# Start-up order of the first tile taken from a small timing model (`plan_start`) for the sync, tensor, scalar and vector queues

A Trainium2 kernel in raw Bass, reviewed for correctness before it was run.

## The reference

~~~python
import numpy as np
import jax
import jax.numpy as jnp
def _softmax(x, axis=-1):
    return jax.nn.softmax(x, axis=axis)
def _gelu(x):
    return jax.nn.gelu(x, approximate=True)
def _silu(x):
    return jax.nn.silu(x)
def _sigmoid(x):
    return jax.nn.sigmoid(x)
def _layernorm(x, axis=-1, eps=1e-05):
    m = jnp.mean(x, axis=axis, keepdims=True)
    v = jnp.var(x, axis=axis, keepdims=True)
    return (x - m) / jnp.sqrt(v + eps)
def _scatter_add(tgt, idx, src, axis=0):
    return tgt.at[idx].add(src)
def _segment_sum(src, seg, n):
    return jax.ops.segment_sum(src, seg, n)
kernel_name = 'mk_dlrm_tower_d1_rec_r8_258692'
def setup_inputs(seed: int=0):
    np.random.seed(seed)
    _w = jnp.asarray
    def _rec_inputs():
        import jax
        import jax.numpy as jnp
        _tk = jax.random.key(seed)
        dense_ctx = jax.random.normal(jax.random.fold_in(_tk, 190), (512, 16), jnp.float32)
        ids = jnp.stack([jax.random.randint(jax.random.fold_in(_tk, 200 + f), (512,), 0, v, jnp.int32) for f, v in enumerate([1000, 1000, 1250, 1250, 12500, 1250, 12500, 125000, 125000, 1250, 1250, 12500, 12500, 1250, 125000, 12500, 1000, 1000, 1000, 12500, 1000, 1250, 1000, 1250, 12500, 12500, 1000, 1250, 1000, 1000, 1000, 1000])], axis=1)
        tbl_0 = 0.05 * jax.random.normal(jax.random.fold_in(_tk, 500 + 0), (1000, 64), jnp.float32)
        tbl_1 = 0.05 * jax.random.normal(jax.random.fold_in(_tk, 500 + 1), (1000, 64), jnp.float32)
        tbl_2 = 0.05 * jax.random.normal(jax.random.fold_in(_tk, 500 + 2), (1250, 64), jnp.float32)
        tbl_3 = 0.05 * jax.random.normal(jax.random.fold_in(_tk, 500 + 3), (1250, 64), jnp.float32)
        tbl_4 = 0.05 * jax.random.normal(jax.random.fold_in(_tk, 500 + 4), (12500, 64), jnp.float32)
        tbl_5 = 0.05 * jax.random.normal(jax.random.fold_in(_tk, 500 + 5), (1250, 64), jnp.float32)
        tbl_6 = 0.05 * jax.random.normal(jax.random.fold_in(_tk, 500 + 6), (12500, 64), jnp.float32)
        tbl_7 = 0.05 * jax.random.normal(jax.random.fold_in(_tk, 500 + 7), (125000, 64), jnp.float32)
        tbl_8 = 0.05 * jax.random.normal(jax.random.fold_in(_tk, 500 + 8), (125000, 64), jnp.float32)
        tbl_9 = 0.05 * jax.random.normal(jax.random.fold_in(_tk, 500 + 9), (1250, 64), jnp.float32)
        tbl_10 = 0.05 * jax.random.normal(jax.random.fold_in(_tk, 500 + 10), (1250, 64), jnp.float32)
        tbl_11 = 0.05 * jax.random.normal(jax.random.fold_in(_tk, 500 + 11), (12500, 64), jnp.float32)
        tbl_12 = 0.05 * jax.random.normal(jax.random.fold_in(_tk, 500 + 12), (12500, 64), jnp.float32)
        tbl_13 = 0.05 * jax.random.normal(jax.random.fold_in(_tk, 500 + 13), (1250, 64), jnp.float32)
        tbl_14 = 0.05 * jax.random.normal(jax.random.fold_in(_tk, 500 + 14), (125000, 64), jnp.float32)
        tbl_15 = 0.05 * jax.random.normal(jax.random.fold_in(_tk, 500 + 15), (12500, 64), jnp.float32)
        tbl_16 = 0.05 * jax.random.normal(jax.random.fold_in(_tk, 500 + 16), (1000, 64), jnp.float32)
        tbl_17 = 0.05 * jax.random.normal(jax.random.fold_in(_tk, 500 + 17), (1000, 64), jnp.float32)
        tbl_18 = 0.05 * jax.random.normal(jax.random.fold_in(_tk, 500 + 18), (1000, 64), jnp.float32)
        tbl_19 = 0.05 * jax.random.normal(jax.random.fold_in(_tk, 500 + 19), (12500, 64), jnp.float32)
        tbl_20 = 0.05 * jax.random.normal(jax.random.fold_in(_tk, 500 + 20), (1000, 64), jnp.float32)
        tbl_21 = 0.05 * jax.random.normal(jax.random.fold_in(_tk, 500 + 21), (1250, 64), jnp.float32)
        tbl_22 = 0.05 * jax.random.normal(jax.random.fold_in(_tk, 500 + 22), (1000, 64), jnp.float32)
        tbl_23 = 0.05 * jax.random.normal(jax.random.fold_in(_tk, 500 + 23), (1250, 64), jnp.float32)
        tbl_24 = 0.05 * jax.random.normal(jax.random.fold_in(_tk, 500 + 24), (12500, 64), jnp.float32)
        tbl_25 = 0.05 * jax.random.normal(jax.random.fold_in(_tk, 500 + 25), (12500, 64), jnp.float32)
        tbl_26 = 0.05 * jax.random.normal(jax.random.fold_in(_tk, 500 + 26), (1000, 64), jnp.float32)
        tbl_27 = 0.05 * jax.random.normal(jax.random.fold_in(_tk, 500 + 27), (1250, 64), jnp.float32)
        tbl_28 = 0.05 * jax.random.normal(jax.random.fold_in(_tk, 500 + 28), (1000, 64), jnp.float32)
        tbl_29 = 0.05 * jax.random.normal(jax.random.fold_in(_tk, 500 + 29), (1000, 64), jnp.float32)
        tbl_30 = 0.05 * jax.random.normal(jax.random.fold_in(_tk, 500 + 30), (1000, 64), jnp.float32)
        tbl_31 = 0.05 * jax.random.normal(jax.random.fold_in(_tk, 500 + 31), (1000, 64), jnp.float32)
        _rk = jax.random.fold_in(_tk, 7)
        W_top1 = 0.0441942 * jax.random.normal(jax.random.fold_in(_tk, 801), (512, 512), jnp.float32)
        W_top2 = 0.0441942 * jax.random.normal(jax.random.fold_in(_tk, 802), (512, 256), jnp.float32)
        W_top3 = 0.0625 * jax.random.normal(jax.random.fold_in(_tk, 803), (256, 1), jnp.float32)
        b_top1 = jnp.zeros((512,), jnp.float32)
        b_top2 = jnp.zeros((256,), jnp.float32)
        return (dense_ctx, ids, tbl_0, tbl_1, tbl_2, tbl_3, tbl_4, tbl_5, tbl_6, tbl_7, tbl_8, tbl_9, tbl_10, tbl_11, tbl_12, tbl_13, tbl_14, tbl_15, tbl_16, tbl_17, tbl_18, tbl_19, tbl_20, tbl_21, tbl_22, tbl_23, tbl_24, tbl_25, tbl_26, tbl_27, tbl_28, tbl_29, tbl_30, tbl_31, W_top1, b_top1, W_top2, b_top2, W_top3)
    dense_ctx, ids, tbl_0, tbl_1, tbl_2, tbl_3, tbl_4, tbl_5, tbl_6, tbl_7, tbl_8, tbl_9, tbl_10, tbl_11, tbl_12, tbl_13, tbl_14, tbl_15, tbl_16, tbl_17, tbl_18, tbl_19, tbl_20, tbl_21, tbl_22, tbl_23, tbl_24, tbl_25, tbl_26, tbl_27, tbl_28, tbl_29, tbl_30, tbl_31, W_top1, b_top1, W_top2, b_top2, W_top3 = _rec_inputs()
    def _L0_rec_setup():
        import jax, jax.numpy as jnp
        import numpy as np
        B = 256
        NUM_FIELDS = 32
        EMBED = 64
        P = NUM_FIELDS * (NUM_FIELDS - 1) // 2
        _ROW, _COL = np.triu_indices(NUM_FIELDS, k=1)
        ROW_IDX = jnp.asarray(_ROW, dtype=jnp.int32)
        COL_IDX = jnp.asarray(_COL, dtype=jnp.int32)
        key = jax.random.key(seed)
        k1, k2 = jax.random.split(key)
        emb_inputs = jax.random.normal(k1, (B, NUM_FIELDS, EMBED), dtype=jnp.float32)
        fan_in = P * EMBED
        fan_out = EMBED
        std = float(np.sqrt(2.0 / (fan_in + fan_out)))
        kernel = jax.random.normal(k2, (EMBED, P, EMBED), dtype=jnp.float32) * std
        return {'emb_inputs': emb_inputs, 'kernel': kernel}
    _L0_rec_all = _L0_rec_setup()
    _L0_rec_in = {k: v for k, v in _L0_rec_all.items() if k in ('kernel',)}
    del _L0_rec_all
    return {'dense_ctx': dense_ctx, 'ids': ids, 'tbl_0': tbl_0, 'tbl_1': tbl_1, 'tbl_2': tbl_2, 'tbl_3': tbl_3, 'tbl_4': tbl_4, 'tbl_5': tbl_5, 'tbl_6': tbl_6, 'tbl_7': tbl_7, 'tbl_8': tbl_8, 'tbl_9': tbl_9, 'tbl_10': tbl_10, 'tbl_11': tbl_11, 'tbl_12': tbl_12, 'tbl_13': tbl_13, 'tbl_14': tbl_14, 'tbl_15': tbl_15, 'tbl_16': tbl_16, 'tbl_17': tbl_17, 'tbl_18': tbl_18, 'tbl_19': tbl_19, 'tbl_20': tbl_20, 'tbl_21': tbl_21, 'tbl_22': tbl_22, 'tbl_23': tbl_23, 'tbl_24': tbl_24, 'tbl_25': tbl_25, 'tbl_26': tbl_26, 'tbl_27': tbl_27, 'tbl_28': tbl_28, 'tbl_29': tbl_29, 'tbl_30': tbl_30, 'tbl_31': tbl_31, 'W_top1': W_top1, 'b_top1': b_top1, 'W_top2': W_top2, 'b_top2': b_top2, 'W_top3': W_top3, 'L0_rec_kernel': _L0_rec_in['kernel']}
def reference(dense_ctx, ids, tbl_0, tbl_1, tbl_2, tbl_3, tbl_4, tbl_5, tbl_6, tbl_7, tbl_8, tbl_9, tbl_10, tbl_11, tbl_12, tbl_13, tbl_14, tbl_15, tbl_16, tbl_17, tbl_18, tbl_19, tbl_20, tbl_21, tbl_22, tbl_23, tbl_24, tbl_25, tbl_26, tbl_27, tbl_28, tbl_29, tbl_30, tbl_31, W_top1, b_top1, W_top2, b_top2, W_top3, L0_rec_kernel):
    import jax
    import jax.numpy as jnp
    def _L0_rec_ref(emb_inputs, kernel):
        import jax, jax.numpy as jnp
        import numpy as np
        B = 256
        NUM_FIELDS = 32
        EMBED = 64
        P = NUM_FIELDS * (NUM_FIELDS - 1) // 2
        _ROW, _COL = np.triu_indices(NUM_FIELDS, k=1)
        ROW_IDX = jnp.asarray(_ROW, dtype=jnp.int32)
        COL_IDX = jnp.asarray(_COL, dtype=jnp.int32)
        p = emb_inputs[:, ROW_IDX]
        q = emb_inputs[:, COL_IDX]
        return jnp.einsum('bne,hne,bnh->bn', p, kernel, q)
    e = jnp.stack([tbl_0[ids[:, 0]], tbl_1[ids[:, 1]], tbl_2[ids[:, 2]], tbl_3[ids[:, 3]], tbl_4[ids[:, 4]], tbl_5[ids[:, 5]], tbl_6[ids[:, 6]], tbl_7[ids[:, 7]], tbl_8[ids[:, 8]], tbl_9[ids[:, 9]], tbl_10[ids[:, 10]], tbl_11[ids[:, 11]], tbl_12[ids[:, 12]], tbl_13[ids[:, 13]], tbl_14[ids[:, 14]], tbl_15[ids[:, 15]], tbl_16[ids[:, 16]], tbl_17[ids[:, 17]], tbl_18[ids[:, 18]], tbl_19[ids[:, 19]], tbl_20[ids[:, 20]], tbl_21[ids[:, 21]], tbl_22[ids[:, 22]], tbl_23[ids[:, 23]], tbl_24[ids[:, 24]], tbl_25[ids[:, 25]], tbl_26[ids[:, 26]], tbl_27[ids[:, 27]], tbl_28[ids[:, 28]], tbl_29[ids[:, 29]], tbl_30[ids[:, 30]], tbl_31[ids[:, 31]]], axis=1)
    z = _L0_rec_ref(e, L0_rec_kernel)
    z = z.reshape(z.shape[0], -1)
    h = jnp.concatenate([z, dense_ctx], axis=1)
    h = jnp.maximum(h @ W_top1 + b_top1, 0.0)
    h = jnp.maximum(h @ W_top2 + b_top2, 0.0)
    y = h @ W_top3
    return y
_drawn_inputs = setup_inputs
def setup_inputs(seed=0):
    import zlib
    import numpy as np
    out = dict(_drawn_inputs(seed))
    spreads = {'b_top1': (0.0, 0.1), 'b_top2': (0.0, 0.1)}
    factors = {'tbl_0': 8.0,
     'tbl_1': 8.0,
     'tbl_2': 8.0,
     'tbl_3': 8.0,
     'tbl_4': 8.0,
     'tbl_5': 8.0,
     'tbl_6': 8.0,
     'tbl_7': 8.0,
     'tbl_8': 8.0,
     'tbl_9': 8.0,
     'tbl_10': 8.0,
     'tbl_11': 8.0,
     'tbl_12': 8.0,
     'tbl_13': 8.0,
     'tbl_14': 8.0,
     'tbl_15': 8.0,
     'tbl_16': 8.0,
     'tbl_17': 8.0,
     'tbl_18': 8.0,
     'tbl_19': 8.0,
     'tbl_20': 8.0,
     'tbl_21': 8.0,
     'tbl_22': 8.0,
     'tbl_23': 8.0,
     'tbl_24': 8.0,
     'tbl_25': 8.0,
     'tbl_26': 8.0,
     'tbl_27': 8.0,
     'tbl_28': 8.0,
     'tbl_29': 8.0,
     'tbl_30': 8.0,
     'tbl_31': 8.0,
     'L0_rec_kernel': 8.0}
    for name, (base, spread) in spreads.items():
        noise = np.random.default_rng([zlib.crc32(name.encode()), seed]).standard_normal(out[name].shape)
        drawn = base * np.exp(spread * noise) if base else spread * noise
        out[name] = jnp.asarray(drawn.astype(out[name].dtype))
    for name, factor in factors.items():
        out[name] = (out[name] * factor).astype(out[name].dtype)
    return out
~~~

## The kernel before

This version passed the check below.

~~~python
from contextlib import ExitStack
import concourse.bass as bass
from concourse import mybir
FP32 = mybir.dt.float32
FP32R = mybir.dt.float32r
INT32 = mybir.dt.int32
ALU = mybir.AluOpType
ACT = mybir.ActivationFunctionType
AX_X = mybir.AxisListType.X
P = 128
FIELDS = 32
EMB = 64
NPAIR = FIELDS * (FIELDS - 1) // 2
GROUP = 4
NGROUP = FIELDS // GROUP
KCOLS = NPAIR * EMB
KCHUNK = 16
CW = KCOLS // KCHUNK
HW = CW // 2
BANK = 512
PIECE = 2 * BANK
SLOTS = 3
PRODS = 6
RAWS = 3
QS = 4
PART = 8
SCALAR_SHARE = [0.25, 0.36, 0.36, 0.36]
V_WEIGHT = [3.0, 3.0, 3.0, 3.0]
T_APART = 3
def pair_column(i, j):
    return j * (j - 1) // 2 + i
def plan_pieces():
    edges = [0, 6] + list(range(16, NPAIR + 1, 16))
    columns = [(i, j) for j in range(FIELDS) for i in range(j)]
    pieces = []
    for lo, hi in zip(edges, edges[1:]):
        runs = []
        for i, j in columns[lo:hi]:
            if runs and runs[-1][0] == j:
                runs[-1][2] = i + 1
            else:
                runs.append([j, i, i + 1])
        pieces.append(runs)
    return pieces
def plan_reductions(pieces, tile, tiles, busy):
    last = tile == tiles - 1
    clock, tensor, pool, taken = 0.0, 0.0, 0.0, -9
    kinds, shares = [], []
    for k, piece in enumerate(pieces):
        w = sum(i1 - i0 for _, i0, i1 in piece)
        a = round(w * SCALAR_SHARE[tile])
        n = w - a
        clock += 0.0667 * w + 0.068 * len(piece) + (0.0 if tile else 0.6)
        tensor = max(tensor, clock - 2.0) + 0.055 * w + (0.25 if tile or last else 0.1)
        pool = max(pool, clock - 1.0) + (0.0 if last else 0.79)
        cost_t, cost_g = 0.11 * n + 0.2, 0.125 * n + 0.5
        options = [(0.068 + 0.0667 * n + V_WEIGHT[tile], "V")]
        if n >= 6 and k not in busy and k - taken >= T_APART:
            options.append((max(tensor, clock) + cost_t - clock, "T"))
        if n >= 6 and not (last and k >= len(pieces) - 4):
            options.append((max(pool, clock) + cost_g - clock, "G"))
        kind = "V" if last and k >= len(pieces) - 2 else min(options)[1]
        if kind == "V":
            clock += 0.068 + 0.0667 * n
        elif kind == "T":
            tensor, taken = max(tensor, clock) + cost_t, k
            clock += 0.068 + 0.0083 * n
        else:
            pool = max(pool, clock) + cost_g
            clock += 0.068 + 0.0083 * n
        kinds.append(kind)
        shares.append(a)
    return kinds, shares
def dlrm_tower(nc, dense, ids, tables, k_raw, w1, b1, w2, b2, w3, ident_in, y_out):
    TILES = ids.shape[1]
    D1 = w1.shape[2]
    D2 = w2.shape[2]
    A1, A2 = w1.shape[1], w2.shape[1]
    M1, M2 = D1 // P, D2 // P
    NDENSE = dense.shape[2]
    TOWER = 4
    TOWER_AT = [4, 9, 14, 19]
    T_LAG = 3
    Q_LAG = 1
    G_LAG = 4
    F_LAG = 3
    NOT_T = [at - T_LAG - d for at in TOWER_AT for d in range(T_APART)]
    pieces = plan_pieces()
    NP = len(pieces)
    plans = [plan_reductions(pieces, t, TILES, NOT_T if t else []) for t in range(TILES)]
    kinds = [plan[0] for plan in plans]
    shares = [plan[1] for plan in plans]
    width = [sum(i1 - i0 for _, i0, i1 in piece) for piece in pieces]
    col0 = [pair_column(piece[0][1], piece[0][0]) for piece in pieces]
    last_piece = [max(k for k in range(NP) if pieces[k][0][0] // GROUP <= g) for g in range(NGROUP)]
    chunk_of = [-(-(col0[k] + width[k]) * EMB // CW) - 1 for k in range(NP)]
    def count(kind, t, k):
        n = sum(kinds[s].count(kind) for s in range(t))
        return n + kinds[t][:k + 1].count(kind)
    assert all(a > 0 for share in shares for a in share)
    rest = [[w - a for w, a in zip(width, share)] for share in shares]
    with ExitStack() as ctx:
        def sb(name, shape, dt=FP32):
            return ctx.enter_context(nc.sbuf_tensor(name, shape, dt))
        def psum(name, shape):
            return ctx.enter_context(nc.psum_tensor(name, shape, FP32))
        def sem(name):
            return ctx.enter_context(nc.semaphore(name))
        ksplit = sb("ksplit", [P, KCOLS], FP32R)
        early = sb("early", [P, max(RAWS * HW, A1 * D1 + A2 * D2)])
        kraw = early[:, 0:RAWS * HW].rearrange("p (s n) -> p s n", s=RAWS)
        w1_sb = early[:, 0:A1 * D1].rearrange("p (a m) -> p a m", a=A1)
        w2_sb = early[:, A1 * D1:A1 * D1 + A2 * D2].rearrange("p (a m) -> p a m", a=A2)
        ids_sb = sb("ids_sb", [P, TILES, FIELDS], INT32)
        emb = sb("emb", [P, 2, FIELDS, EMB])
        twice = sb("twice", [P, 2, GROUP, 2, EMB])
        qhi = sb("qhi", [P, QS, GROUP * P], FP32R)
        qlo = sb("qlo", [P, QS, GROUP * P], FP32R)
        prod = sb("prod", [P, PRODS, PIECE])
        z = sb("z", [P, 2, D1])
        ident = sb("ident", [P, P])
        w3_sb = sb("w3_sb", [P, M2])
        b1_sb = sb("b1_sb", [P, M1])
        b2_sb = sb("b2_sb", [P, M2])
        act_t = sb("act_t", [P, D1])
        h1_t = sb("h1_t", [P, D1])
        y_sb = sb("y_sb", [1, 2, P])
        ps_t = psum("ps_t", [P, SLOTS, PIECE])
        ps_q = psum("ps_q", [P, GROUP * P])
        ps_m = psum("ps_m", [P, BANK])
        ids_in = sem("ids_in")
        ident_sem = sem("ident_sem")
        weights_in = sem("weights_in")
        dense_in = [sem(f"dense_in{b}") for b in range(2)]
        raw_in = [sem(f"raw_in{s}") for s in range(RAWS)]
        emb_in = [[sem(f"emb_in{b}_{g}") for g in range(NGROUP)] for b in range(2)]
        khi_done = sem("khi_done")
        klo_done = sem("klo_done")
        twice_in = [sem(f"twice_in{b}") for b in range(2)]
        turned = sem("turned")
        qhi_done = sem("qhi_done")
        qlo_done = sem("qlo_done")
        pairs_done = sem("pairs_done")
        mult_done = sem("mult_done")
        vsum_done = sem("vsum_done")
        asum_done = sem("asum_done")
        tsum_done = sem("tsum_done")
        gsum_step = sem("gsum_step")
        tfinal_done = sem("tfinal_done")
        gfinal_done = sem("gfinal_done")
        tower_mm = sem("tower_mm")
        tower_act = sem("tower_act")
        y_stored = [sem(f"y_stored{b}") for b in range(2)]
        def side_steps(t, k):
            steps = []
            if t < TILES and k - T_LAG >= 0 and kinds[t][k - T_LAG] == "T":
                steps.append(("T", t, k - T_LAG))
            if t > 0 and k < T_LAG and kinds[t - 1][NP + k - T_LAG] == "T":
                steps.append(("T", t - 1, NP + k - T_LAG))
            if t > 0 and k in TOWER_AT:
                steps.append(("M", t - 1, TOWER_AT.index(k)))
            return steps
        users = [u for t in range(TILES + 1) for k in range(NP if t < TILES else TOWER_AT[-1] + 1)
                 for u in side_steps(t, k)]
        assert len(set(users)) == len(users)
        def wait_ps_m_free(pe, user):
            n = users.index(user)
            if n == 0:
                return
            kind, t, k = users[n - 1]
            if kind == "T":
                pe.wait_ge(tfinal_done, count("T", t, k))
            else:
                pe.wait_ge(tower_act, t * TOWER + k + 1)
        K_AHEAD = 4
        def chunks_at(k):
            if k < 0:
                return range(0, K_AHEAD)
            return range(K_AHEAD + k, K_AHEAD + k + 1) if K_AHEAD + k < KCHUNK else range(0)
        def wait_emb(eng, t, g):
            eng.wait_ge(emb_in[t % 2][g], 16 * GROUP * (t // 2 + 1))
        TURN_AT, LOW_AT = [{} for _ in range(TILES)], [{} for _ in range(TILES)]
        for t in range(TILES):
            at = {1: 0, 2: 1, 3: 2, 4: 5, 5: 8, 6: 13, 7: 19} if t == 0 else {3: 0, 4: 4, 5: 8, 6: 12, 7: 17}
            for g, k in at.items():
                TURN_AT[t][k] = t * NGROUP + g
                lag = Q_LAG if t or g > 2 else 0
                LOW_AT[t][k + lag] = t * NGROUP + g
            if t + 1 < TILES:
                for g, k in {0: 22, 1: 25, 2: 28}.items():
                    TURN_AT[t][k] = LOW_AT[t][k + Q_LAG] = (t + 1) * NGROUP + g
        HALVINGS = (EMB // PART).bit_length() - 1
        block = ctx.enter_context(nc.Block())
        @block.sync
        def _(sp):
            def load_chunk(c):
                if c >= RAWS:
                    sp.wait_ge(klo_done, c - RAWS + 1)
                sp.dma_start(kraw[:, c % RAWS, :], k_raw[c]).then_inc(raw_in[c % RAWS], 16)
            def double_rows(n):
                t, g = divmod(n, NGROUP)
                wait_emb(sp, t, g)
                if n >= 2:
                    sp.wait_ge(turned, n - 1)
                src = emb[:, t % 2, GROUP * g:GROUP * (g + 1), :]
                for copy in range(2):
                    sp.dma_start(twice[:, n % 2, :, copy, :], src).then_inc(twice_in[n % 2], 16)
            sp.dma_start(ids_sb[:], ids).then_inc(ids_in, 16)
            load_chunk(0)
            sp.dma_start(ident[:], ident_in).then_inc(ident_sem, 16)
            for c in range(1, RAWS):
                load_chunk(c)
            n = 0
            for c in range(RAWS, KCHUNK):
                load_chunk(c)
                if c % 2 == 1 and n < NGROUP:
                    double_rows(n)
                    n += 1
            sp.wait_ge(klo_done, KCHUNK)
            sp.dma_start(w1_sb, w1).then_inc(weights_in, 16)
            sp.dma_start(w2_sb, w2).then_inc(weights_in, 16)
            for n in range(n, TILES * NGROUP):
                double_rows(n)
        @block.gpsimd
        def _(pool):
            steps = [0]
            def gather(t, f):
                if t >= 2 and f == 0:
                    pool.wait_ge(mult_done, (t - 1) * NP)
                pool.indirect_dma_start(
                    emb[:, t % 2, f, :], None, tables[f],
                    bass.IndirectOffsetOnAxis(ap=ids_sb[:, t, f:f + 1], axis=0),
                ).then_inc(emb_in[t % 2][f // GROUP], 16)
            def halve(t, k):
                pool.wait_ge(mult_done, t * NP + k + 1)
                v = prod[:, (t * NP + k) % PRODS, 0:rest[t][k] * EMB].rearrange("p (n e) -> p n e", e=EMB)
                w = EMB // 2
                while w >= PART:
                    if w < EMB // 2:
                        pool.wait_ge(gsum_step, steps[0])
                    pool.tensor_tensor(v[:, :, 0:w], v[:, :, 0:w], v[:, :, w:2 * w], ALU.add).then_inc(gsum_step, 1)
                    steps[0] += 1
                    w //= 2
            pool.wait_ge(ids_in, 16)
            for f in range(FIELDS):
                gather(0, f)
            for t in range(TILES):
                for k in range(NP):
                    if kinds[t][k] == "G":
                        halve(t, k)
                    if t + 1 < TILES:
                        for f in range(k * FIELDS // NP, (k + 1) * FIELDS // NP):
                            gather(t + 1, f)
        @block.scalar
        def _(act):
            def split_chunk(c):
                act.wait_ge(raw_in[c % RAWS], 16 * (c // RAWS + 1))
                for half in range(2):
                    o = c * CW + half * HW
                    rows = slice(half * 64, half * 64 + 64)
                    last = act.activation(ksplit[rows, o:o + HW], kraw[rows, c % RAWS, :], ACT.Copy)
                last.then_inc(khi_done, 1)
            def high_q(n):
                t, g = divmod(n, NGROUP)
                act.wait_ge(turned, n + 1)
                if n >= QS:
                    s, h = divmod(n - QS, NGROUP)
                    act.wait_ge(pairs_done, s * NP + last_piece[h] + 1)
                act.activation(qhi[:, n % QS], ps_q[:], ACT.Copy).then_inc(qhi_done, 1)
            def load_dense(t):
                if t >= 2:
                    act.wait_ge(tower_mm, (t - 2) * TOWER + 1)
                act.dma_start(z[:, t % 2, NPAIR:NPAIR + NDENSE], dense[:, t]).then_inc(dense_in[t % 2], 16)
            def tower(t, step):
                act.wait_ge(tower_mm, t * TOWER + step + 1)
                if step == 0:
                    last = act.activation(act_t[:], ps_m[:], ACT.Copy)
                elif step == 1:
                    act.wait_ge(weights_in, 80)
                    for m in range(M1):
                        last = act.activation(h1_t[:, m * P:(m + 1) * P], ps_m[:, m * P:(m + 1) * P],
                                              ACT.Relu, bias=b1_sb[:, m:m + 1])
                elif step == 2:
                    for m in range(M2):
                        last = act.activation(act_t[:, m * P:(m + 1) * P], ps_m[:, m * P:(m + 1) * P],
                                              ACT.Relu, bias=b2_sb[:, m:m + 1])
                else:
                    if t >= 2:
                        act.wait_ge(y_stored[t % 2], 16 * (t // 2))
                    last = act.activation(y_sb[:, t % 2, :], ps_m[0:1, 0:P], ACT.Copy)
                last.then_inc(tower_act, 1)
                if step == 0 and t + 2 < TILES:
                    load_dense(t + 2)
                if step == TOWER - 1:
                    act.wait_ge(tower_act, (t + 1) * TOWER)
                    act.dma_start(y_out[:, t * P:(t + 1) * P], y_sb[:, t % 2, :]).then_inc(y_stored[t % 2], 16)
            def sum_share(t, k):
                act.wait_ge(mult_done, t * NP + k + 1)
                for c in range(rest[t][k], width[k]):
                    src = prod[:, (t * NP + k) % PRODS, c * EMB:(c + 1) * EMB]
                    last = act.activation(src, src, ACT.Copy, accum_out=z[:, t % 2, col0[k] + c:col0[k] + c + 1])
                last.then_inc(asum_done, 1)
            act.dma_start(w3_sb[:], w3).then_inc(weights_in, 16)
            act.dma_start(b1_sb[:], b1).then_inc(weights_in, 16)
            act.dma_start(b2_sb[:], b2).then_inc(weights_in, 16)
            load_dense(0)
            load_dense(1)
            for c in chunks_at(-1):
                split_chunk(c)
            high_q(0)
            for t in range(TILES):
                for k in range(NP):
                    if t > 0 and k + 1 in TOWER_AT:
                        tower(t - 1, TOWER_AT.index(k + 1))
                    if t == 0:
                        for c in chunks_at(k):
                            split_chunk(c)
                    if k in TURN_AT[t]:
                        high_q(TURN_AT[t][k])
                    sum_share(t, k)
            for step in range(TOWER):
                tower(TILES - 1, step)
            act.wait_ge(y_stored[0], 16 * ((TILES + 1) // 2))
            act.wait_ge(y_stored[1], 16 * (TILES // 2))
        @block.vector
        def _(dve):
            def split_chunk(c):
                dve.wait_ge(khi_done, c + 1)
                for half in range(2):
                    o = c * CW + half * HW
                    rows = slice(half * 64, half * 64 + 64)
                    other = slice(64 - half * 64, 128 - half * 64)
                    last = dve.tensor_tensor(ksplit[other, o:o + HW], kraw[rows, c % RAWS, :],
                                             ksplit[rows, o:o + HW], ALU.subtract)
                last.then_inc(klo_done, 1)
            def low_q(n):
                dve.wait_ge(qhi_done, n + 1)
                dve.tensor_tensor(qlo[:, n % QS], ps_q[:], qhi[:, n % QS], ALU.subtract).then_inc(qlo_done, 1)
            def multiply(t, k):
                n = t * NP + k
                if t >= 2 and k == 0:
                    dve.wait_ge(tower_mm, (t - 2) * TOWER + 1)
                if n >= PRODS:
                    s, h = divmod(n - PRODS, NP)
                    done = {"V": vsum_done, "T": tsum_done, "G": gfinal_done}[kinds[s][h]]
                    dve.wait_ge(done, count(kinds[s][h], s, h))
                    dve.wait_ge(asum_done, n - PRODS + 1)
                dve.wait_ge(pairs_done, n + 1)
                o = 0
                for j, i0, i1 in pieces[k]:
                    w = (i1 - i0) * EMB
                    last = dve.tensor_tensor(
                        prod[:, n % PRODS, o:o + w], ps_t[:, n % SLOTS, o:o + w],
                        emb[:, t % 2, i0:i1, :].rearrange("p i e -> p (i e)"), ALU.mult)
                    o += w
                last.then_inc(mult_done, 1)
            def sum_piece(t, k):
                dve.wait_ge(mult_done, t * NP + k + 1)
                src = prod[:, (t * NP + k) % PRODS, 0:rest[t][k] * EMB].rearrange("p (n e) -> p n e", e=EMB)
                dve.tensor_reduce(z[:, t % 2, col0[k]:col0[k] + rest[t][k]], src, AX_X, ALU.add).then_inc(vsum_done, 1)
            def finish_sum(t, k):
                dve.wait_ge(tsum_done, count("T", t, k))
                src = ps_m[:, 0:rest[t][k] * PART].rearrange("p (n r) -> p n r", r=PART)
                dve.tensor_reduce(z[:, t % 2, col0[k]:col0[k] + rest[t][k]], src, AX_X, ALU.add).then_inc(tfinal_done, 1)
            def finish_halved(t, k):
                dve.wait_ge(gsum_step, HALVINGS * count("G", t, k))
                src = prod[:, (t * NP + k) % PRODS, 0:rest[t][k] * EMB].rearrange("p (n e) -> p n e", e=EMB)
                dve.tensor_reduce(z[:, t % 2, col0[k]:col0[k] + rest[t][k]], src[:, :, 0:PART],
                                  AX_X, ALU.add).then_inc(gfinal_done, 1)
            for c in chunks_at(-1):
                split_chunk(c)
            low_q(0)
            for t in range(TILES):
                for k in range(NP):
                    multiply(t, k)
                    if k in LOW_AT[t]:
                        low_q(LOW_AT[t][k])
                    if t == 0:
                        for c in chunks_at(k):
                            split_chunk(c)
                    for lag, kind, do in ((1, "V", sum_piece), (F_LAG, "T", finish_sum), (G_LAG, "G", finish_halved)):
                        s, h = divmod(t * NP + k - lag, NP)
                        if s >= 0 and kinds[s][h] == kind:
                            do(s, h)
            t = TILES - 1
            for lag, kind, do in ((G_LAG, "G", finish_halved), (F_LAG, "T", finish_sum), (1, "V", sum_piece)):
                for h in range(NP - lag, NP):
                    if kinds[t][h] == kind:
                        do(t, h)
        @block.tensor
        def _(pe):
            def turn(n):
                pe.wait_ge(twice_in[n % 2], 32 * (n // 2 + 1))
                if n >= 1:
                    pe.wait_ge(qlo_done, n)
                for f in range(GROUP):
                    last = pe.transpose(ps_q[:, f * P:(f + 1) * P],
                                        twice[:, n % 2, f].rearrange("p a e -> p (a e)"), ident[:])
                last.then_inc(turned, 1)
            def bilinear(t, k):
                n = t * NP + k
                pe.wait_ge(qlo_done, t * NGROUP + pieces[k][-1][0] // GROUP + 1)
                if t == 0:
                    pe.wait_ge(klo_done, chunk_of[k] + 1)
                if n >= SLOTS:
                    pe.wait_ge(mult_done, n - SLOTS + 1)
                o = 0
                for j, i0, i1 in pieces[k]:
                    q = (t * NGROUP + j // GROUP) % QS
                    f = j % GROUP
                    i = i0
                    while i < i1:
                        w = min((i1 - i) * EMB, BANK - o % BANK)
                        src = pair_column(i, j) * EMB
                        dst = ps_t[:, n % SLOTS, o:o + w]
                        pe.matmul(dst, qhi[:, q, f * P:(f + 1) * P], ksplit[:, src:src + w],
                                  start=True, stop=False)
                        last = pe.matmul(dst, qlo[:, q, f * P:(f + 1) * P], ksplit[:, src:src + w],
                                         start=False, stop=True)
                        o += w
                        i += w // EMB
                last.then_inc(pairs_done, 1)
            def sum_piece(t, k):
                wait_ps_m_free(pe, ("T", t, k))
                pe.wait_ge(mult_done, t * NP + k + 1)
                w = rest[t][k]
                src = prod[:, (t * NP + k) % PRODS, 0:w * EMB].rearrange("p (n s r) -> p s n r", n=w, r=PART)
                dst = ps_m[:, 0:w * PART].rearrange("p (n r) -> p n r", r=PART)
                for s in range(EMB // PART):
                    last = pe.matmul(dst, ident[:], src[:, s], start=(s == 0), stop=(s == EMB // PART - 1))
                last.then_inc(tsum_done, 1)
            def tower(t, step):
                wait_ps_m_free(pe, ("M", t, step))
                if step == 0:
                    pe.wait_ge(vsum_done, count("V", t, NP - 1))
                    pe.wait_ge(asum_done, (t + 1) * NP)
                    pe.wait_ge(tfinal_done, count("T", t, NP - 1))
                    pe.wait_ge(gfinal_done, count("G", t, NP - 1))
                    pe.wait_ge(dense_in[t % 2], 16 * (t // 2 + 1))
                    for a in range(A1):
                        last = pe.transpose(ps_m[:, a * P:(a + 1) * P], z[:, t % 2, a * P:(a + 1) * P], ident[:])
                elif step == 1:
                    pe.wait_ge(weights_in, 80)
                    pe.wait_ge(tower_act, t * TOWER + step)
                    for m in range(M1):
                        for a in range(A1):
                            last = pe.matmul(ps_m[:, m * P:(m + 1) * P], w1_sb[:, a, m * P:(m + 1) * P],
                                             act_t[:, a * P:(a + 1) * P], start=(a == 0), stop=(a == A1 - 1))
                elif step == 2:
                    pe.wait_ge(tower_act, t * TOWER + step)
                    for m in range(M2):
                        for a in range(A2):
                            last = pe.matmul(ps_m[:, m * P:(m + 1) * P], w2_sb[:, a, m * P:(m + 1) * P],
                                             h1_t[:, a * P:(a + 1) * P], start=(a == 0), stop=(a == A2 - 1))
                else:
                    pe.wait_ge(tower_act, t * TOWER + step)
                    for a in range(M2):
                        last = pe.matmul(ps_m[0:1, 0:P], w3_sb[:, a:a + 1], act_t[:, a * P:(a + 1) * P],
                                         start=(a == 0), stop=(a == M2 - 1))
                last.then_inc(tower_mm, 1)
            def side(t, k):
                for kind, s, what in side_steps(t, k):
                    (sum_piece if kind == "T" else tower)(s, what)
            pe.wait_ge(ident_sem, 16)
            turn(0)
            for t in range(TILES):
                for k in range(NP):
                    bilinear(t, k)
                    if k in TURN_AT[t]:
                        turn(TURN_AT[t][k])
                    side(t, k)
            for k in range(TOWER_AT[-1] + 1):
                side(TILES, k)
def kernel(dense_ctx, ids, W_top1, b_top1, W_top2, b_top2, W_top3, L0_rec_kernel, **tbls):
    import numpy as np
    import concourse.bacc as bacc
    from concourse.bass_utils import run_bass_kernel_spmd
    batch = ids.shape[0]
    tiles = batch // P
    row, col = np.triu_indices(FIELDS, k=1)
    order = np.lexsort((row, col))
    k = np.asarray(L0_rec_kernel)[:, order, :].reshape(EMB, KCHUNK, 2, HW)
    w1 = np.asarray(W_top1)
    w1 = np.concatenate([w1[:NPAIR][order], w1[NPAIR:]], axis=0)
    w2 = np.asarray(W_top2)
    def by_partition(a):
        return np.ascontiguousarray(a.reshape(-1, P, a.shape[1]).transpose(1, 0, 2))
    ins = {
        "dense": by_partition(np.asarray(dense_ctx)),
        "ids": by_partition(np.asarray(ids)),
        **{f"tbl_{f}": np.ascontiguousarray(tbls[f"tbl_{f}"]) for f in range(FIELDS)},
        "k_raw": np.ascontiguousarray(k.transpose(1, 2, 0, 3).reshape(KCHUNK, P, HW)),
        "w1": by_partition(w1),
        "b1": np.ascontiguousarray(np.asarray(b_top1).reshape(-1, P).T),
        "w2": by_partition(w2),
        "b2": np.ascontiguousarray(np.asarray(b_top2).reshape(-1, P).T),
        "w3": np.ascontiguousarray(np.asarray(W_top3).reshape(-1, P).T),
        "identity": np.eye(P, dtype=np.float32),
    }
    nc = bacc.Bacc("TRN2", target_bir_lowering=False, num_devices=1)
    ap = {n: nc.dram_tensor(n, a.shape, mybir.dt.from_np(a.dtype), kind="ExternalInput").ap() for n, a in ins.items()}
    y = nc.dram_tensor("y", (1, batch), FP32, kind="ExternalOutput").ap()
    dlrm_tower(nc, ap["dense"], ap["ids"], [ap[f"tbl_{f}"] for f in range(FIELDS)], ap["k_raw"], ap["w1"], ap["b1"],
               ap["w2"], ap["b2"], ap["w3"], ap["identity"], y)
    out = run_bass_kernel_spmd(nc, [ins], core_ids=[0])
    return out.results[0]["y"].reshape(batch, 1)
~~~

## The change

The first tile must split sixteen kernel chunks into high and low parts, turn eight field groups and run its 32 pieces, and a fixed table used to interleave that work. The change replaces the table with `plan_start`, a greedy model of the vector engine that takes groups first, then pieces, then chunks as each becomes ready. It emits one time-sorted order per engine, so pieces start as soon as their group and chunk exist instead of waiting behind chunks needed only later. Tiles 1 to 3 keep their old order, through a shared `piece(t, k)` in each of the scalar, vector and tensor blocks.

~~~diff
--- before.py
+++ after.py
@@ -25,8 +25,13 @@
 QS = 4
 PART = 8
 SCALAR_SHARE = [0.25, 0.36, 0.36, 0.36]
 V_WEIGHT = [3.0, 3.0, 3.0, 3.0]
+FIRST_GROUP = 12.0
+GROUP_PERIOD = 4.2
+HI_COST = 1.84
+LO_COST = 2.2
+SUM_COST = 0.5
 T_APART = 3
 def pair_column(i, j):
     return j * (j - 1) // 2 + i
 def plan_pieces():
@@ -70,8 +75,51 @@
             clock += 0.068 + 0.0083 * n
         kinds.append(kind)
         shares.append(a)
     return kinds, shares
+def plan_start(pieces):
+    order = {e: [] for e in ("sync", "tensor", "scalar", "vector")}
+    turn = [FIRST_GROUP + GROUP_PERIOD * g for g in range(NGROUP)]
+    low, mult, split = [], [], []
+    clock = scalar = 0.0
+    while len(mult) < len(pieces):
+        c, g, k = len(split), len(low), len(mult)
+        ready = []
+        if g < NGROUP:
+            ready.append((turn[g] + 1.4, 0, "group"))
+        group = pieces[k][-1][0] // GROUP
+        chunk = (pair_column(pieces[k][-1][2] - 1, pieces[k][-1][0]) * EMB) // CW
+        if group < g and chunk < c:
+            start = max(low[group], split[chunk], mult[k - SLOTS] if k >= SLOTS else 0.0) + 0.1
+            ready.append((start + 0.9, 1, "piece"))
+        if c < KCHUNK:
+            load = 2.5 if c < RAWS else split[c - RAWS] + 0.1
+            arrive = max(load + 2.2, 4.6 + 1.5 * c)
+            ready.append((max(arrive, scalar) + HI_COST, 2, "chunk"))
+        now = [r for r in ready if r[0] <= clock]
+        at, _, what = min(now, key=lambda r: r[1]) if now else min(ready)
+        clock = max(clock, at)
+        if what == "group":
+            order["sync"].append((turn[g] - 2.5, "group", g))
+            order["tensor"].append((turn[g], "group", g))
+            order["scalar"].append((turn[g] + 0.9, "group", g))
+            clock += 0.6
+            low.append(clock)
+        elif what == "piece":
+            order["tensor"].append((start, "piece", k))
+            clock += 0.0667 * sum(i1 - i0 for _, i0, i1 in pieces[k]) + 0.07 * len(pieces[k])
+            order["scalar"].append((clock, "piece", k))
+            mult.append(clock)
+            clock += SUM_COST
+        else:
+            order["sync"].append((load, "chunk", c))
+            scalar = max(arrive, scalar) + HI_COST
+            order["scalar"].append((scalar - HI_COST, "chunk", c))
+            clock += LO_COST
+            split.append(clock)
+        order["vector"].append((at, what, {"group": g, "piece": k, "chunk": c}[what]))
+    assert len(split) == KCHUNK and len(low) == NGROUP
+    return {e: [(what, n) for _, what, n in sorted(o, key=lambda x: x[0])] for e, o in order.items()}
 def dlrm_tower(nc, dense, ids, tables, k_raw, w1, b1, w2, b2, w3, ident_in, y_out):
     TILES = ids.shape[1]
     D1 = w1.shape[2]
     D2 = w2.shape[2]
@@ -171,22 +219,16 @@
             if kind == "T":
                 pe.wait_ge(tfinal_done, count("T", t, k))
             else:
                 pe.wait_ge(tower_act, t * TOWER + k + 1)
-        K_AHEAD = 4
-        def chunks_at(k):
-            if k < 0:
-                return range(0, K_AHEAD)
-            return range(K_AHEAD + k, K_AHEAD + k + 1) if K_AHEAD + k < KCHUNK else range(0)
+        start = plan_start(pieces)
         def wait_emb(eng, t, g):
             eng.wait_ge(emb_in[t % 2][g], 16 * GROUP * (t // 2 + 1))
         TURN_AT, LOW_AT = [{} for _ in range(TILES)], [{} for _ in range(TILES)]
         for t in range(TILES):
-            at = {1: 0, 2: 1, 3: 2, 4: 5, 5: 8, 6: 13, 7: 19} if t == 0 else {3: 0, 4: 4, 5: 8, 6: 12, 7: 17}
-            for g, k in at.items():
-                TURN_AT[t][k] = t * NGROUP + g
-                lag = Q_LAG if t or g > 2 else 0
-                LOW_AT[t][k + lag] = t * NGROUP + g
+            if t > 0:
+                for g, k in {3: 0, 4: 4, 5: 8, 6: 12, 7: 17}.items():
+                    TURN_AT[t][k] = LOW_AT[t][k + Q_LAG] = t * NGROUP + g
             if t + 1 < TILES:
                 for g, k in {0: 22, 1: 25, 2: 28}.items():
                     TURN_AT[t][k] = LOW_AT[t][k + Q_LAG] = (t + 1) * NGROUP + g
         HALVINGS = (EMB // PART).bit_length() - 1
@@ -207,20 +249,17 @@
                     sp.dma_start(twice[:, n % 2, :, copy, :], src).then_inc(twice_in[n % 2], 16)
             sp.dma_start(ids_sb[:], ids).then_inc(ids_in, 16)
             load_chunk(0)
             sp.dma_start(ident[:], ident_in).then_inc(ident_sem, 16)
-            for c in range(1, RAWS):
-                load_chunk(c)
-            n = 0
-            for c in range(RAWS, KCHUNK):
-                load_chunk(c)
-                if c % 2 == 1 and n < NGROUP:
+            for what, n in start["sync"]:
+                if what == "group":
                     double_rows(n)
-                    n += 1
+                elif n > 0:
+                    load_chunk(n)
             sp.wait_ge(klo_done, KCHUNK)
             sp.dma_start(w1_sb, w1).then_inc(weights_in, 16)
             sp.dma_start(w2_sb, w2).then_inc(weights_in, 16)
-            for n in range(n, TILES * NGROUP):
+            for n in range(NGROUP, TILES * NGROUP):
                 double_rows(n)
         @block.gpsimd
         def _(pool):
             steps = [0]
@@ -304,21 +343,24 @@
             act.dma_start(b1_sb[:], b1).then_inc(weights_in, 16)
             act.dma_start(b2_sb[:], b2).then_inc(weights_in, 16)
             load_dense(0)
             load_dense(1)
-            for c in chunks_at(-1):
-                split_chunk(c)
-            high_q(0)
-            for t in range(TILES):
+            def piece(t, k):
+                if t > 0 and k + 1 in TOWER_AT:
+                    tower(t - 1, TOWER_AT.index(k + 1))
+                if k in TURN_AT[t]:
+                    high_q(TURN_AT[t][k])
+                sum_share(t, k)
+            for what, n in start["scalar"]:
+                if what == "chunk":
+                    split_chunk(n)
+                elif what == "group":
+                    high_q(n)
+                else:
+                    piece(0, n)
+            for t in range(1, TILES):
                 for k in range(NP):
-                    if t > 0 and k + 1 in TOWER_AT:
-                        tower(t - 1, TOWER_AT.index(k + 1))
-                    if t == 0:
-                        for c in chunks_at(k):
-                            split_chunk(c)
-                    if k in TURN_AT[t]:
-                        high_q(TURN_AT[t][k])
-                    sum_share(t, k)
+                    piece(t, k)
             for step in range(TOWER):
                 tower(TILES - 1, step)
             act.wait_ge(y_stored[0], 16 * ((TILES + 1) // 2))
             act.wait_ge(y_stored[1], 16 * (TILES // 2))
@@ -366,23 +408,26 @@
                 dve.wait_ge(gsum_step, HALVINGS * count("G", t, k))
                 src = prod[:, (t * NP + k) % PRODS, 0:rest[t][k] * EMB].rearrange("p (n e) -> p n e", e=EMB)
                 dve.tensor_reduce(z[:, t % 2, col0[k]:col0[k] + rest[t][k]], src[:, :, 0:PART],
                                   AX_X, ALU.add).then_inc(gfinal_done, 1)
-            for c in chunks_at(-1):
-                split_chunk(c)
-            low_q(0)
-            for t in range(TILES):
+            def piece(t, k):
+                multiply(t, k)
+                if k in LOW_AT[t]:
+                    low_q(LOW_AT[t][k])
+                for lag, kind, do in ((1, "V", sum_piece), (F_LAG, "T", finish_sum), (G_LAG, "G", finish_halved)):
+                    s, h = divmod(t * NP + k - lag, NP)
+                    if s >= 0 and kinds[s][h] == kind:
+                        do(s, h)
+            for what, n in start["vector"]:
+                if what == "chunk":
+                    split_chunk(n)
+                elif what == "group":
+                    low_q(n)
+                else:
+                    piece(0, n)
+            for t in range(1, TILES):
                 for k in range(NP):
-                    multiply(t, k)
-                    if k in LOW_AT[t]:
-                        low_q(LOW_AT[t][k])
-                    if t == 0:
-                        for c in chunks_at(k):
-                            split_chunk(c)
-                    for lag, kind, do in ((1, "V", sum_piece), (F_LAG, "T", finish_sum), (G_LAG, "G", finish_halved)):
-                        s, h = divmod(t * NP + k - lag, NP)
-                        if s >= 0 and kinds[s][h] == kind:
-                            do(s, h)
+                    piece(t, k)
             t = TILES - 1
             for lag, kind, do in ((G_LAG, "G", finish_halved), (F_LAG, "T", finish_sum), (1, "V", sum_piece)):
                 for h in range(NP - lag, NP):
                     if kinds[t][h] == kind:
@@ -460,16 +505,22 @@
                 last.then_inc(tower_mm, 1)
             def side(t, k):
                 for kind, s, what in side_steps(t, k):
                     (sum_piece if kind == "T" else tower)(s, what)
+            def piece(t, k):
+                bilinear(t, k)
+                if k in TURN_AT[t]:
+                    turn(TURN_AT[t][k])
+                side(t, k)
             pe.wait_ge(ident_sem, 16)
-            turn(0)
-            for t in range(TILES):
+            for what, n in start["tensor"]:
+                if what == "group":
+                    turn(n)
+                else:
+                    piece(0, n)
+            for t in range(1, TILES):
                 for k in range(NP):
-                    bilinear(t, k)
-                    if k in TURN_AT[t]:
-                        turn(TURN_AT[t][k])
-                    side(t, k)
+                    piece(t, k)
             for k in range(TOWER_AT[-1] + 1):
                 side(TILES, k)
 def kernel(dense_ctx, ids, W_top1, b_top1, W_top2, b_top2, W_top3, L0_rec_kernel, **tbls):
     import numpy as np
~~~

## The check

The check is the build for the chip, then a run in the instruction-level simulator with its race detector on. The run must end, and the outputs must be finite and agree with the reference within bounds. The ways it can end:

A. it passes
B. a data race: two accesses to the same memory (SBUF, PSUM or DRAM) that nothing orders, a PSUM bank conflict among them
C. a semaphore race: a wait that different increments can meet, or an increment or clear that is not ordered with a wait and can change what the wait sees
D. deadlock or hang: instructions wait on each other for ever, whether the build finds the cycle, the simulator stops, or the run times out
E. NaN or inf turns up in an output or on the way
F. wrong values: finite, but they differ from the reference by more than the check allows
G. a read of memory that was never written or still holds another tile's data, or an access out of bounds
H. the build refuses the kernel: no space, an operand or instruction that the hardware rules do not allow, or a check of the builder such as low-precision accumulation
I. the chip stops the program with an error

## The review, before the run

The semaphores are unchanged, and only the program order of tile 0 moves. The main risk is a cycle between queues. Each queue is sorted by a planned time, so a dependency is safe if its producer's key is below its consumer's key.

**Dependencies the model keeps**
- `turn(n)` needs `qlo_done >= n`. The key of `low_q(n-1)` is `turn[n-1]+1.4`, below `turn[n]`, so this is safe.
- `high_q(n)` for n = 4..7 needs pieces 0, 2, 5 and 8 through `last_piece`. The model omits this, but those pieces have tensor keys 16.0, 24.1, 28.2 and 34.1 against scalar keys 29.7, 33.9, 38.1 and 42.3. Safe.
- `load_chunk(c)` waits for `klo_done`, and its key is `split[c-3]+0.1`. Safe.
- `double_rows(n)` for n < 8 waits for `turned >= n-1`, which is 5.9 earlier in plan time. Safe.
- `multiply` waits on the reducers of piece n-6. `sum_share(k-6)` has key `mult[k-6]`, below `mult[k-3]+1.0`. Safe.
- `ps_m` handover: T pieces are at least 3 apart and `finish_sum` lags by 3, as before. Safe.
- The vector list is sorted by ready time rather than dispatch time. Each kind stays in index order, and every piece follows its group and chunk. Safe.

**Buffers and counts.** `kraw`, `twice`, `ps_q`, `qhi`/`qlo` and `ps_t` slots keep their waits. The planner's chunk index equals `chunk_of[k]`. Shapes, dtypes and arithmetic are untouched, so no new race or wrong value is visible.

**The dependency the model does not contain.** After its planned list, sync runs `sp.wait_ge(klo_done, KCHUNK)`, loads `w1` and `w2` over `kraw`, and only then runs `for n in range(NGROUP, TILES * NGROUP): double_rows(n)`. Hence `double_rows(8)` needs all 16 chunks split. Its consumer is still inside tile 0. `{0: 22, 1: 25, 2: 28}` gives `TURN_AT[0][22] = 8`, and tensor's `piece(0, 22)` calls `turn(8)`, which waits for `twice_in[0] >= 160`. Groups 0, 2, 4 and 6 supply only 128.

So chunk 15 must be split without needing any tensor work after `bilinear(0, 22)`. The old table split chunk 15 at k = 11. In the new plan chunks have the lowest priority.

Working `plan_start` through:
- Chunks 0 to 6 finish by 26.2, while the groups gate the pieces.
- Pieces 2 to 13 then fill the vector engine until 49.9.
- After that it alternates two chunks with about four pieces. Chunks 7, 8 precede pieces 14–17; chunks 9, 10 precede 18–21; chunks 11, 12 precede 22–25.

The vector sort keys near the end are:
- chunk 13: 69.5
- pieces 22 and 23: 75.4
- piece 24: 77.6
- chunk 14: 78.5
- piece 25: 78.8
- chunk 15: 80.7

When vector reaches piece 23, `klo_done` is 14. `multiply(0, 23)` waits for `pairs_done >= 24`, meaning `bilinear(0, 23)`. Tensor sits before that in `turn(8)`, waiting for sync. Sync waits for `klo_done >= 16`, and chunks 14 and 15 lie behind piece 23 on vector. The cycle is closed.

If piece 19 is of kind T, vector stops one piece sooner. `finish_sum(0, 19)` needs the tensor side step that follows `turn(8)`.

Scalar closes a second cycle. `piece(0, 22)` (key 77.8) runs `high_q(8)`, which waits for `turned >= 9`. Scalar's `split_chunk(15)` has key 78.9 and is behind it, so `khi_done` cannot reach 16 either.

No DMA or pool work can raise these counts. The Trainium skill's page "Debugging Trainium Hangs" lists an unsatisfiable set of semaphore waits among the usual causes of a hang, and this is one. Nothing earlier looks able to fail first.

Least trusted place: `sp.wait_ge(klo_done, KCHUNK)` in front of `double_rows(8)`, against `TURN_AT[0][22]`.

Chances: A 4%, B 2%, C 1%, D 90%, E 0.5%, F 1%, G 0.5%, H 0.5%, I 0.5%.

Forecast: D.

## The result

The version deadlocked.

~~~text
DeadlockException: Deadlock detected!
simulate(): machine quiescent with 10 timeline(s) still parked — deadlock:
  core 0 I-114: parked on SemWait { wait: SyncWait { sync_type: semaphore, id: 125, ant_name: Some("klo_done"), wait_mode: sem_ge_imm, wait_value: Some(16), wait_reg: None }, receive_overhead_ns: 0 }
  core 0 I-1176: parked on SemWait { wait: SyncWait { sync_type: semaphore, id: 128, ant_name: Some("turned"), wait_mode: sem_ge_imm, wait_value: Some(9), wait_reg: None }, receive_overhead_ns: 4 }
  core 0 I-2226: parked on SemWait { wait: SyncWait { sync_type: semaphore, id: 135, ant_name: Some("tsum_done"), wait_mode: sem_ge_imm, wait_value: Some(7), wait_reg: None }, receive_overhead_ns: 7 }
  core 0 I-2228: parked on DeviceAcquire { device: Engine { engine: DVE, component: WAIT_STAGE }, role: OTHER, parts: DeviceParts { mask: 65535, mode: 0 } }
  core 0 I-2231: parked on DeviceAcquire { device: Engine { engine: DVE, component: WAIT_STAGE }, role: OTHER, parts: DeviceParts { mask: 65535, mode: 0 } }
  core 0 I-3322: parked on SemWait { wait: SyncWait { sync_type: semaphore, id: 126, ant_name: Some("twice_in0"), wait_mode: sem_ge_imm, wait_value: Some(160), wait_reg: None }, receive_overhead_ns: 12 }
  core 0 I-453: parked on SemWait { wait: SyncWait { sync_type: semaphore, id: 132, ant_name: Some("mult_done"), wait_mode: sem_ge_imm, wait_value: Some(24), wait_reg: None }, receive_overhead_ns: 35 }
  core 0 I-455: parked on DeviceAcquire { device: Engine { engine: Pool, component: WAIT_STAGE }, role: OTHER, parts: DeviceParts { mask: 65535, mode: 0 } }
  core 0 I-457: parked on DeviceAcquire { device: Engine { engine: Pool, component: WAIT_STAGE }, role: OTHER, parts: DeviceParts { mask: 65535, mode: 0 } }
  core 0 I-459: parked on DeviceAcquire { device: Engine { engine: Pool, component: WAIT_STAGE }, role: OTHER, parts: DeviceParts { mask: 65535, mode: 0 } }
  Core 0: DVE waits for PE, PE waits for SP, SP waits for DVE.
  Core 0: DVE is stuck at I-2226 (TensorReduce, kernel.py:406): tsum_done (Sem135) is 6 and must be >= 7. PE I-3336 (Matmult, kernel.py:475) would add 1, but comes 13 instructions after I-3322, where PE is stuck; 27 more instructions would add to it.
  Core 0: PE is stuck at I-3322 (EventSemaphore, just before kernel.py:442): twice_in0 (Sem126) is 128 and must be >= 160. SP I-118 (DMACopy, kernel.py:249) would add 16, but comes 3 instructions after I-114, where SP is stuck; 23 more instructions would add to it.
[cut]
~~~

## The repair

A later version passed the same check. Against the failing version:

~~~diff
--- before.py
+++ after.py
@@ -255,10 +255,12 @@
                     double_rows(n)
                 elif n > 0:
                     load_chunk(n)
+            double_rows(NGROUP)
+            double_rows(NGROUP + 1)
             sp.wait_ge(klo_done, KCHUNK)
             sp.dma_start(w1_sb, w1).then_inc(weights_in, 16)
             sp.dma_start(w2_sb, w2).then_inc(weights_in, 16)
-            for n in range(NGROUP, TILES * NGROUP):
+            for n in range(NGROUP + 2, TILES * NGROUP):
                 double_rows(n)
         @block.gpsimd
         def _(pool):
~~~

## Which parts matter

Each of these was run through the same check:

- only the part of the repair at lines 258 to 258 (from `sp.wait_ge(klo_done, KCHUNK)`) of the failing version: failed with a data race ("RaceCondition: Single-core race (core 0) / WRITE(twice) without proper synchronization with prior op WRITE(twice) that updates twice_in0 to 176, but this WRITE only waited on twice_in0 >= 160. Both are SDMA packets (numbered per (queue, engine) ring, over the whole run, in the order their producers registered them): prior is packets on HWDGE queue of SP (qSPDynamicHW) engines 0,1,2,3,4,5,6,7,8,9,10,11,12,13,14,15 (#40 on engine 0); current is packets on HWDGE queue of SP (qSPDynamicHW) engines 0,1,2,3,4,5,6,7,8,9,10,11,12,13,14,15 (#44 on engine 0): same")
- only the part of the repair at lines 261 to 261 (from `for n in range(NGROUP, TILES * NGROUP):`) of the failing version: deadlocked, as before

## Why

The cycle joins three lines.

- Sync: after its planned list it runs `sp.wait_ge(klo_done, KCHUNK)`, then the `w1` and `w2` loads, and only then `for n in range(NGROUP, TILES * NGROUP):` with `double_rows(8)` first.
- Tensor: `{0: 22, 1: 25, 2: 28}` gives `TURN_AT[0][22] = 8`. So `piece(0, 22)` runs `bilinear(0, 22)`, then `turn(8)`, then `side(0, 22)`.
- Vector: its order comes from `plan_start`, which gives chunks the lowest priority. The last chunks land behind piece 22.

`plan_start` knows the eight groups, the pieces and the chunks of tile 0. It does not know that group 8, for tile 1, is turned inside tile 0, behind a wait for all sixteen chunks.

**Tensor.** `turn(8)` waits for `twice_in[0]` at 32 * (8 // 2 + 1) = 160. Groups 0, 2, 4 and 6 supply 4 * 32 = 128. The message shows 128 against 160.

**Sync.** `double_rows(8)` would add the missing increments. It stands after the `klo_done` wait, and sync is parked there on 16.

**Vector.** It is parked in a `TensorReduce` on `tsum_done` 7, which is `finish_sum`. The matmul that would add the increment comes 13 instructions after tensor's stop. Four transposes of `turn(8)` and eight matmuls of one `sum_piece` fit in 13. An intervening `bilinear(0, 23)` adds at least four matmuls and does not fit.

The pending sum is therefore the one in `side(0, 22)`, for piece 19. Vector stands in `piece(0, 22)`, after `multiply(0, 22)`, at `finish_sum(0, 19)`. Pool fits this: it waits for `mult_done` 24, which is piece 23. The splits that `klo_done` still lacks lie behind vector's stop.

So vector waits for tensor, tensor for sync, and sync for vector, as the tool says. Scalar is parked on `turned` 9, which is `high_q(8)`.

The old table split chunk 15 at k = 11, well before piece 22. The `klo_done` wait stood in front of `double_rows(8)` then too, and was harmless.

**The repair.** The added `double_rows(NGROUP)` and `double_rows(NGROUP + 1)` stand before the `klo_done` wait and break the edge from `turn(8)` and `turn(9)` to that wait. Group 10, turned at piece 28 of tile 0, is still loaded behind it, and the repaired version passed. This is a cure. The wait protects only `kraw`, which shares `early` with `w1_sb` and `w2_sb`, and it still precedes those loads. `double_rows` reads `emb` and writes `twice`, and keeps its own waits on `emb_in` and `turned`.

The new loop start, `NGROUP + 2`, is needed so that groups 8 and 9 are not loaded twice. Alone it deadlocks as before. The hoist alone gets past the deadlock and then races.

In that race run the loop issues group 8 again and raises `twice_in0` to 176 and 192. `turn(8)` waits only for 160. The printed write, which waited only for 160, fits `double_rows(10)`, ordered by `turned` 9. Packets #40 and #44 fit too: the four copies of the repeated groups 8 and 9 come first. The repeated loads stand after sync's `klo_done` wait, so that wait was met in this run.

**Not settled.** The printed text gives no value for `klo_done` or `khi_done`. Sync had passed `load_chunk(15)`, which waits for `klo_done` 13, so one to three chunks were missing; which number rests on the hand trace. Whether hoisting group 8 alone would be enough was not run. Nor does it show whether scalar's order would have hung by itself.

## On a chip

It would hang a chip too: each queue's order is fixed in the code and no timing can supply the missing increments. The page "Debugging Trainium Hangs" gives an unsatisfiable set of semaphore waits as a cause of kernel hangs; no chip run is shown.

## The review in hindsight

The forecast was right. The deciding step was to follow sync past the end of its planned list, to "Hence `double_rows(8)` needs all 16 chunks split", and to set that against `TURN_AT[0][22]`. The figures 128 and 160 for `twice_in[0]` and the stop at `high_q(8)` on scalar match the printed message.

There is one small flaw. The main line has vector stopping at `multiply(0, 23)`, and leaves "If piece 19 is of kind T" as a side branch. The run took that branch: vector stopped at `finish_sum(0, 19)`. The review did not work out `kinds[0][19]`, which `plan_reductions` fixes at build time. The cycle closes either way.

The statement that `klo_done` is 14 at the stop is neither confirmed nor contradicted by the printed text. The same holds for the claim that scalar closes a second cycle of its own.

## What to carry to other kernels

When a planner replaces a hand-written order, list every wait in each queue, including those after the planned part, and check whether anything inside the planned span needs what stands behind them. Work prefetched for the next tile is easily left out of such a model. When an issue is moved ahead of a wait, take it out of its old place too: here the repeated loads turned a deadlock into a data race.
